# A change to a kernel

A Trainium2 kernel in raw Bass. Each change is traced through the code before it is run; then its result is given, and at the end why.

## The inputs

From the reference program:

~~~python
kernel_name = 'mk_macaron_d1_jaxref_r8_33ab12'
_drawn_inputs = setup_inputs
def setup_inputs(seed: int=0):
    np.random.seed(seed)
    _w = jnp.asarray
    def _L0_attn_setup():
        import jax, jax.numpy as jnp
        import numpy as np
        B, N, D = (4, 512, 128)
        EPS = 1e-05
        key = jax.random.key(seed)
        kx, kq, kk, kv, ka, kg, ko = jax.random.split(key, 7)
        s = D ** (-0.5)
        return {'x': jax.random.normal(kx, (B, N, D), dtype=jnp.float32), 'gamma': jnp.ones((D,), dtype=jnp.float32), 'wq': jax.random.normal(kq, (D, D), dtype=jnp.float32) * s, 'wk': jax.random.normal(kk, (D, D), dtype=jnp.float32) * s, 'wv': jax.random.normal(kv, (D, D), dtype=jnp.float32) * s, 'wa': jax.random.normal(ka, (D, 2 * D), dtype=jnp.float32) * s, 'wg': jax.random.normal(kg, (D, D), dtype=jnp.float32) * s, 'wo': jax.random.normal(ko, (D, D), dtype=jnp.float32) * s}
    _L0_attn_in = _L0_attn_setup()
    def _L0_ffn_setup():
        import jax, jax.numpy as jnp
        import numpy as np
        BLOCK = 16
        _GRID = jnp.array([0.0, 0.5, 1.0, 1.5, 2.0, 3.0, 4.0, 6.0], dtype=jnp.float32)
        _MID = jnp.array([0.25, 0.75, 1.25, 1.75, 2.5, 3.5, 5.0], dtype=jnp.float32)
        def fp4_quant_dequant(x):
            shape = x.shape
            xb = x.reshape(shape[:-1] + (shape[-1] // BLOCK, BLOCK))
            scale = jnp.max(jnp.abs(xb), axis=-1, keepdims=True) / 6.0
            scale = jnp.maximum(scale, jnp.float32(1e-12))
            xn = xb / scale
            idx = jnp.searchsorted(_MID, jnp.abs(xn))
            q = _GRID[idx] * jnp.sign(xn) * scale
            return q.reshape(shape)
        def fp4_linear(x, w):
            xq = fp4_quant_dequant(x)
            wq = fp4_quant_dequant(w)
            return jnp.einsum('bsk,nk->bsn', xq, wq)
        key = jax.random.key(seed)
        k1, k2, k3, k4 = jax.random.split(key, 4)
        H, I = (128, 352)
        x = jax.random.normal(k1, (4, 512, H), dtype=jnp.float32)
        w_gate = jax.random.normal(k2, (I, H), dtype=jnp.float32) * 0.02
        w_up = jax.random.normal(k3, (I, H), dtype=jnp.float32) * 0.02
        w_down = jax.random.normal(k4, (H, I), dtype=jnp.float32) * 0.02
        return {'x': x, 'w_gate': w_gate, 'w_up': w_up, 'w_down': w_down}
    _L0_ffn_in = _L0_ffn_setup()
    _d = {'L0_attn_x': _L0_attn_in['x'], 'L0_attn_gamma': _L0_attn_in['gamma'], 'L0_attn_wq': _L0_attn_in['wq'], 'L0_attn_wk': _L0_attn_in['wk'], 'L0_attn_wv': _L0_attn_in['wv'], 'L0_attn_wa': _L0_attn_in['wa'], 'L0_attn_wg': _L0_attn_in['wg'], 'L0_attn_wo': _L0_attn_in['wo'], 'L0_ffn_w_gate': _L0_ffn_in['w_gate'], 'L0_ffn_w_up': _L0_ffn_in['w_up'], 'L0_ffn_w_down': _L0_ffn_in['w_down']}
    _x0 = _d['L0_attn_x']
    _d['L0_attn_x'] = jax.random.normal(jax.random.fold_in(jax.random.key(seed), 1), (8, 256, 128), dtype=_x0.dtype)
    del _x0
    return _d
def setup_inputs(seed=0):
    import zlib
    import numpy as np
    out = dict(_drawn_inputs(seed))
    spreads = {'L0_attn_gamma': (1.0, 0.2)}
    factors = {'L0_ffn_w_gate': 4.936, 'L0_ffn_w_up': 4.626, 'L0_ffn_w_down': 4.722}
    for name, (base, spread) in spreads.items():
        noise = np.random.default_rng([zlib.crc32(name.encode()), seed]).standard_normal(out[name].shape)
        drawn = base * np.exp(spread * noise) if base else spread * noise
        out[name] = jnp.asarray(drawn.astype(out[name].dtype))
    for name, factor in factors.items():
        out[name] = (out[name] * factor).astype(out[name].dtype)
    return out
~~~

## The kernel

This version passes the check below. Parts that the changes do not touch are left out, as marked.

~~~python
from contextlib import ExitStack
import concourse.bass as bass
import numpy as np
from concourse import mybir
ALU = mybir.AluOpType
ACT = mybir.ActivationFunctionType
AX = mybir.AxisListType
F32 = mybir.dt.float32
BF16 = mybir.dt.bfloat16
I32 = mybir.dt.int32
P = 128
BANK = 512
# ... lines 13 to 22 left out
def wait(eng, sem, value):
    if isinstance(value, int) and value <= 0:
        return
    eng.wait_ge(sem, value)
def macaron(nc, x, gamma, wq, wk, wv, wa, wg, wo, w_gate, w_up, w_down, out):
    B, N, D = x.shape
    I = w_gate.shape[0]
    assert D == P and N == 2 * P
    TILES = B * N // P
    PAIRS = TILES // 2
    PD = 2 * D
    PI = 2 * I
    QC = PD + PI
    QB = QC // BLOCK
    CH = [(c, min(P, I - c)) for c in range(0, I, P)]
    NCH = len(CH)
    GU_COLS = 2 * NCH * D
    W_COLS = GU_COLS + I
    REST = CH[-1][1]
    LOADS = 4
    TL = TILES // LOADS
    CHUNK = BANK
# ... lines 45 to 52 stand in the diff
    with ExitStack() as ctx:
        def sb(name, shape, dt=F32):
            return ctx.enter_context(nc.sbuf_tensor(name, shape, dt))
        def sem(name):
            return ctx.enter_context(nc.semaphore(name))
        psum = ctx.enter_context(nc.psum_tensor("psum", [P, 8, BANK], F32))
        x_tok = sb("x_tok", [P, TILES, D])
        ident = sb("ident", [P, P])
# ... lines 61 to 77 left out
        proj_w = sb("proj_w", [P, 6, D])
# ... lines 79 to 87 left out
        q_in = sb("q_in", [P, 2, QC])
# ... lines 89 to 91 left out
        q_val = sb("q_val", [P, 2, QC])
        q_round = sb("q_round", [P, 2, QC])
        q_fp4 = sb("q_fp4", [P, 2, QC])
        pre_T = sb("pre_T", [P, AHEAD, PD])
        xh_T = sb("xh_T", [P, 2, 2, NCH + 1, P])
        silu = sb("silu", [P, 2, 2, I])
        L = B * N
        a_T = sb("a_T", [P, 2, PD])
        a_sq = sb("a_sq", [P, 2, 2, N])
        real_abs = sb("real_abs", [P, L])
        qk = sb("qk", [P, 2, 2, N])
        gate = sb("gate", [P, 2, N])
        q_gate = sb("q_gate", [P, L])
        kv = sb("kv", [P, L])
        side = sb("side", [P, L], BF16)
        y_half = sb("y_half", [P, L])
        radius = sb("radius", [P, L])
# ... lines 109 to 112 left out
        cosine = sb("cosine", [P, L])
# ... lines 114 to 124 stand in the diff
        wd_in = sem("wd_in")
# ... lines 126 to 143 left out
        w_turned = sem("w_turned")
        w_ready = sem("w_ready")
        stated = sem("stated")
        varied = sem("varied")
        pair_stated = sem("pair_stated")
        pair_varied = sem("pair_varied")
        norm_squared = sem("norm_squared")
        mean_turned = sem("mean_turned")
# ... lines 152 to 157 left out
        q_squared = sem("q_squared")
        q_added = sem("q_added")
        q_rounded = sem("q_rounded")
        q_fp4ed = sem("q_fp4ed")
        q_turned = sem("q_turned")
        q_T_ready = sem("q_T_ready")
        gate_done = sem("gate_done")
        up_done = sem("up_done")
        silu_ready = sem("silu_ready")
        hid_ready = sem("hid_ready")
        down_ready = sem("down_ready")
        ffn_added = sem("ffn_added")
# ... lines 170 to 178 stand in the diff
        gate_ready = sem("gate_ready")
        kv_ready = sem("kv_ready")
        side_ready = sem("side_ready")
        radius2_ready = sem("radius2_ready")
        q_gate_ready = sem("q_gate_ready")
        y_half_ready = sem("y_half_ready")
# ... lines 185 to 208 left out
        y_ready = sem("y_ready")
        attn_out = sem("attn_out")
        attn_added = sem("attn_added")
# ... lines 212 to 229 stand in the diff
            return ap.rearrange("p (b k) -> p b k", k=BLOCK)
# ... lines 231 to 234 left out
        def _(sp):
# ... lines 236 to 246 left out
            for i in range(PAIRS):
                sp.wait_ge(ffn_added, pair_of(1, i) + 1)
                sp.dma_start(out_v[:, 2 * i:2 * i + 2, :], x_tok[:, 2 * i:2 * i + 2, :]).then_inc(out_done, 16)
            sp.wait_ge(out_done, 16 * PAIRS)
# ... lines 251 to 274 stand in the diff
                    return pre_T[:, j, t * P:(t + 1) * P]
# ... lines 276 to 282 stand in the diff
                nc.tensor.matmul(psum[:, GATE, 0:I], x_T(j, t), gate_T[:, :], start=True, stop=True).then_inc(gate_done, 1)
            def up_mm(f, j):
                wait(pe, hid_ready, pair_of(f, j))
                if f > 0 and j == 0:
                    pe.wait_ge(attn_added, 2)
                for t in range(2):
# ... lines 289 to 295 stand in the diff
                for t in range(2):
                    for c, (at, n) in enumerate(CH):
                        mm = nc.tensor.matmul(psum[:, DN, t * D:(t + 1) * D], xh_T[0:n, s % 2, t, c, :], down_T[0:n, c, :],
                                              start=(c == 0), stop=(c == NCH - 1))
                mm.then_inc(down_ready, 1)
            def turn_down_weights():
                pe.wait_ge(w_fp4ed, 2)
                for c, (at, n) in enumerate(CH):
                    mm = nc.tensor.transpose(psum[0:n, DN, c * P:(c + 1) * P],
                                             w_raw[:, GU_COLS + at:GU_COLS + at + n], ident[:, :])
# ... lines 306 to 333 stand in the diff
                for t in range(CHUNK_TILES):
                    at = c * CHUNK + t * P
                    mm = nc.tensor.matmul(psum[:, OUT[c], t * D:(t + 1) * D], y_out[:, at:at + P], wo_sb[:, :],
# ... lines 337 to 360 stand in the diff
                for c, (at, n) in enumerate(CH):
                    mm = nc.tensor.transpose(psum[:, (GATE, UP)[m], at:at + n],
                                             w_raw[0:n, (m * NCH + c) * D:(m * NCH + c + 1) * D], ident[0:n, 0:n])
                mm.then_inc(w_turned, 1)
            turn_batch(0, 0)
            pe.wait_ge(w_ready, 2)
            gate_mm(0, 0, 0)
            gate_mm(0, 0, 1)
            up_mm(0, 0)
            turn_batch(0, 1)
            turn_down_weights()
# ... lines 372 to 389 stand in the diff
            project_out(2)
            gate_mm(1, 0, 0)
# ... lines 392 to 402 stand in the diff
        def _(act):
            def square_weights(n, a, b):
                act.wait_ge(w_valued, n)
                nc.scalar.activation(w_sq[:, a:b], w_raw[:, a:b], ACT.Square, scale=SQUARE_SCALE).then_inc(w_squared, 1)
            def turned_weights():
# ... lines 408 to 410 left out
                nc.scalar.copy(up_T[:, :], psum[:, UP, 0:I]).then_inc(w_ready, 1)
            def down_weights():
                act.wait_ge(w_turned, 3)
# ... lines 414 to 452 stand in the diff
                wait(act, hid_ready, pair_of(f, j) - 1)
# ... lines 454 to 519 stand in the diff
                                     ).then_inc(radius_ready, 1)
            act.wait_ge(consts, 4)
            for c in range(CHUNKS):
                at = slice(c * CHUNK, (c + 1) * CHUNK)
# ... lines 524 to 538 left out
            for c in range(CHUNKS):
                at = slice(c * CHUNK, (c + 1) * CHUNK)
                act.wait_ge(frac_ready, c + 1)
                nc.scalar.activation(cosine[:, at], turns[:, at], ACT.Abs).then_inc(abs_ready, 1)
                nc.scalar.activation(sine[:, at], turns[:, at], ACT.Sin, scale=float(2 * np.pi)).then_inc(sin_ready, 1)
# ... lines 544 to 561 stand in the diff
            def layer_norm_scale(f, c):
                n = CHUNK_TILES
                at = slice(c * n, (c + 1) * n)
                turned = f * CHUNKS + c + 1
# ... lines 566 to 575 left out
            def value(q, slot, lo, hi):
                n = (hi - lo) // BLOCK
                pool.wait_ge(q_inverse, q + 1)
                nc.gpsimd.tensor_tensor(blocks(q_val[:, slot, lo:hi]), blocks(q_in[:, slot, lo:hi]),
# ... lines 580 to 587 stand in the diff
                at, slot = slice(2 * i, 2 * i + 2), i % 2
                pool.wait_ge(pair_varied, 2 * i + 2)
                nc.gpsimd.tensor_scalar(pair_sq[:, slot, :], pair_mean_var[:, slot, :, 1], D + EPS, EPS * EPS,
                                        ALU.mult, ALU.add).then_inc(norm_squared, 1)
                nc.gpsimd.tensor_copy(mean[:, at], pair_mean_var[:, slot, :, 0]).then_inc(norm_ready, 1)
# ... lines 593 to 619 stand in the diff
# ... lines 620 to 623 left out
            nc.gpsimd.affine_select(out=ident[:, :], in_=ident[:, :], compare_op=ALU.not_equal, fill=1.0,
# ... lines 625 to 642 stand in the diff
                pool.wait_ge(tangent_ready, c + 1)
                nc.gpsimd.tensor_tensor(y_half[:, at], kv[:, at], sine[:, at], ALU.mult).then_inc(kv_sined, 1)
            def sine_back(c):
                at = slice(c * CHUNK, (c + 1) * CHUNK)
# ... lines 647 to 654 left out
# ... lines 655 to 667 stand in the diff
        def _(dve):
            nc.vector.memset(w_raw[REST:P, (NCH - 1) * D:NCH * D], 0.0).then_inc(w_pad, 1)
            nc.vector.memset(w_raw[REST:P, (2 * NCH - 1) * D:2 * NCH * D], 0.0).then_inc(w_pad, 1)
            def chunk_stats(f, c):
                done = f * CHUNKS + c
                wait(dve, varied, done * CHUNK_TILES)
                for t in range(CHUNK_TILES):
                    nc.vector.bn_stats(stats[:, t, :], x_tok[:, c * CHUNK_TILES + t, :]).then_inc(stated, 1)
# ... lines 676 to 684 left out
            def scales(q, slot, lo, hi):
                a, b = lo // BLOCK, hi // BLOCK
                if lo < PD:
                    dve.wait_ge(x_normed, scales.x_tiles[q])
                block_amax(q_amax[:, slot, a:b], q_in[:, slot, lo:hi]).then_inc(q_amaxed, 1)
                dve.wait_ge(q_amaxed, q + 1)
                wait(dve, q_fp4ed, q - 1)
                nc.vector.tensor_scalar(q_inv[:, slot, a:b], q_amax[:, slot, a:b], 4 * SIXTH * TIE_DOWN,
                                        4 * SCALE_MIN * TIE_DOWN, ALU.mult, ALU.max).then_inc(q_scaled, 1)
                nc.vector.tensor_scalar(q_nscale[:, slot, a:b], q_amax[:, slot, a:b], -4 * SIXTH, -4 * SCALE_MIN,
                                        ALU.mult, ALU.min).then_inc(q_scaled, 1)
                dve.wait_ge(q_scaled, 2 * q + 1)
# ... lines 697 to 724 stand in the diff
                dve.wait_ge(down_ready, pair_of(f, j) + 1)
                nc.vector.scalar_tensor_tensor(out=at, in0=down_ps, scalar=0.5, in1=at, op0=ALU.mult, op1=ALU.add
                                               ).then_inc(ffn_added, 1)
            def attn_stats(i):
                dve.wait_ge(ffn_added, i + 1)
                for t in range(2):
                    nc.vector.bn_stats(stats[:, t, :], x_tok[:, 2 * i + t, :]).then_inc(pair_stated, 1)
                for t in range(2):
# ... lines 733 to 762 stand in the diff
# ... lines 763 to 784 left out
            def norm_a(i):
                dve.wait_ge(norm_ready, 2 * (CHUNKS + i + 1))
                for t in range(2):
                    tile = 2 * i + t
# ... lines 789 to 806 stand in the diff
# ... lines 807 to 809 left out
# ... lines 810 to 839 stand in the diff
                dve.wait_ge(radius_ready, c + 1)
                nc.vector.scalar_tensor_tensor(out=denom[:, at], in0=real_abs[:, at], scalar=2.0, in1=psum[:, HIGH[c], :],
                                               op0=ALU.mult, op1=ALU.add).then_inc(denom_ready, 1)
# ... lines 843 to 918 left out
            batch_scales(1, 1)
# ... lines 920 to 926 stand in the diff
# ... lines 927 to 944 left out
~~~

## The check

Each version is built for the chip and then run in the instruction-level simulator with its race detector on. The run must end, and the outputs must be finite and agree with the reference within bounds. A version can fail by a data race, a semaphore race, a deadlock, NaN or inf, wrong values, a read of memory that it has not written, or a refusal by the build. The simulator fills memory that was never written with NaN and refuses most reads of bytes that still belong to an earlier tile.

## Change 1, to the kernel above

~~~diff
--- before.py
+++ after.py
@@ -45,8 +45,9 @@
     CHUNKS = B * N // CHUNK
     CHUNK_TILES = CHUNK // P
     AHEAD = 4
-    BATCHES = AHEAD // 2
-    ROUNDS = BATCHES + PAIRS
+    BATCHES = (((0, 1), (1, 1), (2, 2)), ((0, 2), (2, 2)))
+    FIRST_ROUND = (0, len(BATCHES[0]) + PAIRS)
+    ROUNDS = FIRST_ROUND[1] + len(BATCHES[1]) + PAIRS
     LAG = 3
     x_v = x.rearrange("b (s p) d -> p (b s) d", p=P)
     out_v = out.rearrange("b (s p) d -> p (b s) d", p=P)
@@ -114,11 +115,13 @@
         sine = sb("sine", [P, L])
         a_norm = tangent
         y_out = kv
-        GATE, UP, TT, SQ, DN, XB, YB = 0, 1, 3, 4, 5, 6, 7
-        SQUARES = ((SQ, SQ), (SQ, YB))
+        GATE, UP, TT, SQ, DN = 0, 1, 3, 5, 7
         up_ps = psum[:, UP:UP + 2, 0:I]
         down_ps = psum[:, DN, 0:PD].rearrange("p (t d) -> p t d", d=D)
-        LOW, HIGH = (3, 1, 0, 7), (4, 2, 5, 6)
+        sq_ps = psum[:, SQ:SQ + 2, :].rearrange("p b n -> p (b n)").bitcast(I32)
+        A_RI, A_QK, A_VG = (0, 6), (1, 3), (2, 4)
+        A_XT = 5
+        LOW, HIGH = (3, 1, 0, 4), (5, 2, 7, 6)
         OUT = HIGH
         x_in = [sem(f"x_in{n}") for n in range(LOADS)]
         w_in = sem("w_in")
@@ -170,9 +173,7 @@
         a_normed = sem("a_normed")
         a_turned = sem("a_turned")
         a_T_ready = sem("a_T_ready")
-        ri_done = sem("ri_done")
-        qk_done = sem("qk_done")
-        vg_done = sem("vg_done")
+        projected = sem("projected")
         a_squared = sem("a_squared")
         real_ready = sem("real_ready")
         qk_copied = sem("qk_copied")
@@ -212,18 +213,17 @@
         def pair_of(f, j):
             return f * PAIRS + j
         def batch(f, b):
-            return f * ROUNDS + b
+            return FIRST_ROUND[f] + b
         def round_of(f, s):
-            return f * ROUNDS + BATCHES + s
-        def parts(q):
-            f, r = divmod(q, ROUNDS)
-            return f * (BATCHES + 2 * PAIRS) + (r if r < BATCHES else 2 * r - BATCHES)
+            return FIRST_ROUND[f] + len(BATCHES[f]) + s
+        def round_of_x(f, j):
+            if j >= AHEAD:
+                return round_of(f, j - AHEAD)
+            return batch(f, [first <= j < first + n for first, n in BATCHES[f]].index(True))
         def cols_of(s):
             return (0 if s + AHEAD < PAIRS else PD), QC
-        def half_of(s, h):
-            lo, hi = cols_of(s)
-            mid = (lo + hi) // 2
-            return (lo, mid) if h == 0 else (mid, hi)
+        def q_slot(f, s):
+            return (len(BATCHES[f]) + s) % 2
         def norm_count(f, j):
             return 2 * (j // 2 + 1) + f * 2 * (CHUNKS + PAIRS)
         def blocks(ap):
@@ -251,24 +251,25 @@
         @block.tensor
         def _(pe):
             def turn_batch(f, b):
-                q = batch(f, b)
+                q, (first, n) = batch(f, b), BATCHES[f][b]
                 pe.wait_ge(q_fp4ed, q + 1)
-                wait(pe, q_T_ready, parts(q))
-                if f > 0 and b == 0:
-                    pe.wait_ge(y_ready, 1)
-                for n in range(4):
-                    mm = nc.tensor.transpose(psum[:, TT, n * P:(n + 1) * P], q_fp4[:, b, n * D:(n + 1) * D], ident[:, :])
+                wait(pe, q_T_ready, q)
+                if f > 0:
+                    pe.wait_ge(y_ready, (1, 4)[b])
+                for k in range(2 * n):
+                    mm = nc.tensor.transpose(psum[:, TT + b % 2, k * P:(k + 1) * P], q_fp4[:, b % 2, k * D:(k + 1) * D],
+                                             ident[:, :])
                 mm.then_inc(q_turned, 1)
-            def turn(f, s, t):
-                q, slot = round_of(f, s), s % 2
-                if t == 0:
-                    pe.wait_ge(q_fp4ed, q + 1)
-                pe.wait_ge(q_T_ready, parts(q) + t)
-                if s + AHEAD < PAIRS:
-                    nc.tensor.transpose(psum[:, TT, NCH * P:(NCH + 1) * P], q_fp4[:, slot, t * D:(t + 1) * D], ident[:, :])
-                for c, (at, n) in enumerate(CH):
-                    mm = nc.tensor.transpose(psum[0:n, TT, c * P:(c + 1) * P],
-                                             q_fp4[:, slot, PD + t * I + at:PD + t * I + at + n], ident[:, :])
+            def turn(f, s):
+                q, slot = round_of(f, s), q_slot(f, s)
+                pe.wait_ge(q_fp4ed, q + 1)
+                pe.wait_ge(q_T_ready, q)
+                for t in range(2):
+                    if s + AHEAD < PAIRS:
+                        nc.tensor.transpose(psum[:, TT + t, NCH * P:(NCH + 1) * P], q_fp4[:, slot, t * D:(t + 1) * D], ident[:, :])
+                    for c, (at, n) in enumerate(CH):
+                        mm = nc.tensor.transpose(psum[0:n, TT + t, c * P:(c + 1) * P],
+                                                 q_fp4[:, slot, PD + t * I + at:PD + t * I + at + n], ident[:, :])
                 mm.then_inc(q_turned, 1)
             def x_T(j, t):
                 if j < AHEAD:
@@ -276,7 +277,7 @@
                 return xh_T[:, j % 2, t, NCH, :]
             def gate_mm(f, j, t):
                 if t == 0:
-                    pe.wait_ge(q_T_ready, parts((batch(f, j // 2) if j < AHEAD else round_of(f, j - AHEAD)) + 1))
+                    pe.wait_ge(q_T_ready, round_of_x(f, j) + 1)
                     if f > 0 and j == 0:
                         pe.wait_ge(y_ready, 3)
                 wait(pe, silu_ready, 2 * pair_of(f, j) + t)
@@ -289,7 +290,7 @@
                     mm = nc.tensor.matmul(psum[:, UP + t, 0:I], x_T(j, t), up_T[:, :], start=True, stop=True)
                 mm.then_inc(up_done, 1)
             def down_mm(f, s):
-                pe.wait_ge(q_T_ready, parts(round_of(f, s) + 1))
+                pe.wait_ge(q_T_ready, round_of(f, s) + 1)
                 wait(pe, ffn_added, pair_of(f, s))
                 if f > 0 and s == 0:
                     pe.wait_ge(attn_added, 3)
@@ -306,28 +307,30 @@
                 mm.then_inc(w_turned, 1)
             def turn_a(i):
                 pe.wait_ge(a_normed, 2 * i + 2)
-                wait(pe, qk_copied, i)
+                if i == 0:
+                    pe.wait_ge(q_rounded, FIRST_ROUND[1])
+                wait(pe, a_T_ready, i)
                 for t in range(2):
                     at = (2 * i + t) * D
-                    mm = nc.tensor.transpose(psum[:, XB, t * P:(t + 1) * P], a_norm[:, at:at + D], ident[:, :])
+                    mm = nc.tensor.transpose(psum[:, A_XT, t * P:(t + 1) * P], a_norm[:, at:at + D], ident[:, :])
                 mm.then_inc(a_turned, 1)
-            def project(i, bank, w, done):
-                for half in range(2):
-                    mm = nc.tensor.matmul(psum[:, bank, half * N:(half + 1) * N], proj_w[:, w + half, :],
-                                          a_T[:, i % 2, :], start=True, stop=True)
-                mm.then_inc(done, 1)
-            def project_ri(i):
+            def project(i):
+                slot = i % 2
+                pe.wait_ge(a_T_ready, i + 1)
                 if i == 0:
                     pe.wait_ge(proj_ready, 1)
-                pe.wait_ge(a_T_ready, i + 1)
-                wait(pe, kv_ready, i)
-                project(i, YB, 0, ri_done)
-            def project_qk(i):
-                pe.wait_ge(a_T_ready, i + 1)
-                project(i, XB, 2, qk_done)
-            def project_vg(i):
-                pe.wait_ge(y_half_ready, i + 1)
-                project(i, YB, 4, vg_done)
+                    pe.wait_ge(hid_ready, PAIRS)
+                    pe.wait_ge(silu_ready, 2 * PAIRS)
+                if i == 1:
+                    pe.wait_ge(q_T_ready, FIRST_ROUND[1])
+                wait(pe, a_squared, i - 1)
+                wait(pe, y_half_ready, i - 1)
+                wait(pe, gate_ready, i - 1)
+                wait(pe, kv_ready, i - 1)
+                for bank, half, w in ((A_RI, 0, 0), (A_RI, 1, 1), (A_QK, 0, 2), (A_QK, 1, 3), (A_VG, 0, 4), (A_VG, 1, 5)):
+                    mm = nc.tensor.matmul(psum[:, bank[slot], half * N:(half + 1) * N], proj_w[:, w, :],
+                                          a_T[:, slot, :], start=True, stop=True)
+                mm.then_inc(projected, 1)
             def project_out(c):
                 pe.wait_ge(y_ready, c + 1)
                 pe.wait_ge(scanned, 2 * c + 2)
@@ -337,24 +340,17 @@
                                           start=True, stop=True)
                 mm.then_inc(attn_out, 1)
             def ffn_step(f, s):
-                heads = f == 0
-                if s + LAG < PAIRS:
-                    gate_mm(f, s + LAG, 0)
-                turn(f, s, 0)
-                if s + LAG < PAIRS:
-                    gate_mm(f, s + LAG, 1)
-                turn(f, s, 1)
-                if heads and s >= 3:
-                    project_ri(s - 3)
-                if s + LAG < PAIRS:
-                    up_mm(f, s + LAG)
-                if heads and s >= 3:
-                    project_qk(s - 3)
+                if f == 0 and s == PAIRS - 1:
+                    turn_a(0)
+                turn(f, s)
+                if f == 0 and s == PAIRS - 1:
+                    project(0)
+                if s + 3 < PAIRS:
+                    gate_mm(f, s + 3, 1)
+                    up_mm(f, s + 3)
                 down_mm(f, s)
-                if heads and s >= 3:
-                    project_vg(s - 3)
-                if heads and s >= 2:
-                    turn_a(s - 2)
+                if s + 4 < PAIRS:
+                    gate_mm(f, s + 4, 0)
             pe.wait_ge(ident_ready, 1)
             pe.wait_ge(w_fp4ed, 1)
             for m in range(2):
@@ -372,18 +368,22 @@
             gate_mm(0, 1, 0)
             gate_mm(0, 1, 1)
             up_mm(0, 1)
-            pe.wait_ge(w_ready, 4)
+            turn_batch(0, 2)
             gate_mm(0, 2, 0)
             gate_mm(0, 2, 1)
             up_mm(0, 2)
+            gate_mm(0, 3, 0)
+            pe.wait_ge(w_ready, 4)
             for s in range(PAIRS):
                 ffn_step(0, s)
-            for i in range(PAIRS - 3, PAIRS):
-                project_ri(i)
-                project_qk(i)
-                project_vg(i)
+            turn_a(1)
+            for i in range(1, PAIRS):
                 if i + 1 < PAIRS:
                     turn_a(i + 1)
+                project(i)
+            pe.wait_ge(kv_ready, PAIRS)
+            pe.wait_ge(gate_ready, PAIRS)
+            pe.wait_ge(qk_copied, PAIRS)
             project_out(0)
             project_out(1)
             turn_batch(1, 0)
@@ -392,11 +392,14 @@
             gate_mm(1, 0, 1)
             up_mm(1, 0)
             project_out(3)
+            gate_mm(1, 1, 0)
+            gate_mm(1, 1, 1)
+            up_mm(1, 1)
             turn_batch(1, 1)
-            for j in range(1, 3):
-                gate_mm(1, j, 0)
-                gate_mm(1, j, 1)
-                up_mm(1, j)
+            gate_mm(1, 2, 0)
+            gate_mm(1, 2, 1)
+            up_mm(1, 2)
+            gate_mm(1, 3, 0)
             for s in range(PAIRS):
                 ffn_step(1, s)
         @block.scalar
@@ -414,39 +417,36 @@
                 nc.scalar.copy(down_T[:, 0:NCH - 1, :], psum[:, DN, 0:(NCH - 1) * P].rearrange("p (c n) -> p c n", n=D)
                                ).then_inc(w_ready, 1)
                 nc.scalar.copy(down_T[0:REST, NCH - 1, :], psum[0:REST, DN, (NCH - 1) * P:NCH * P]).then_inc(w_ready, 1)
-            def norm_x(f, j, at):
+            def norm_x(f, j, slot, at):
                 act.wait_ge(norm_ready, norm_count(f, j))
                 for t in range(2):
                     tile = 2 * j + t
-                    nc.scalar.activation(q_in[:, at[0], at[1] + t * D:at[1] + (t + 1) * D], x_tok[:, tile, :], ACT.Identity,
+                    nc.scalar.activation(q_in[:, slot, at + t * D:at + (t + 1) * D], x_tok[:, tile, :], ACT.Identity,
                                          scale=norm_scale[:, tile:tile + 1], bias=norm_shift[:, tile:tile + 1]
                                          ).then_inc(x_normed, 1)
             def square_batch(f, b):
-                q = batch(f, b)
+                q, n = batch(f, b), BATCHES[f][b][1] * PD
                 act.wait_ge(q_valued, q + 1)
-                wait(act, q_rounded, parts(q))
+                wait(act, q_rounded, q - 1)
                 if f > 0:
-                    act.wait_ge(attn_added, 1)
-                nc.scalar.activation(psum[:, SQ, :].bitcast(I32), q_val[:, b, 0:CHUNK], ACT.Square,
+                    act.wait_ge(attn_added, (1, 4)[b])
+                nc.scalar.activation(sq_ps[:, b % 2 * CHUNK:b % 2 * CHUNK + n], q_val[:, b % 2, 0:n], ACT.Square,
                                      scale=FOURTH_SCALE).then_inc(q_squared, 1)
-            def square(f, s, h):
-                q, (lo, hi), bank = round_of(f, s), half_of(s, h), SQUARES[f][h]
+            def square(f, s):
+                q, (lo, hi) = round_of(f, s), cols_of(s)
                 act.wait_ge(q_valued, q + 1)
-                if f == 0 or s == 0:
-                    act.wait_ge(q_rounded, parts(q) + (h if f == 0 else 0))
-                else:
-                    act.wait_ge(q_rounded, parts(q) + h - 1)
-                if f > 0 and s == 0 and h == 1:
-                    act.wait_ge(y_ready, CHUNKS)
-                nc.scalar.activation(psum[:, bank, 0:hi - lo].bitcast(I32), q_val[:, s % 2, lo:hi], ACT.Square,
+                act.wait_ge(q_rounded, q)
+                nc.scalar.activation(sq_ps[:, lo:hi], q_val[:, q_slot(f, s), lo:hi], ACT.Square,
                                      scale=FOURTH_SCALE).then_inc(q_squared, 1)
             def copy_batch(f, b):
-                act.wait_ge(q_turned, parts(batch(f, b)) + 1)
-                nc.scalar.copy(pre_T[:, 2 * b:2 * b + 2, :].rearrange("p j n -> p (j n)"), psum[:, TT, :]).then_inc(q_T_ready, 1)
-            def copy(f, s, t):
-                act.wait_ge(q_turned, parts(round_of(f, s)) + t + 1)
+                first, n = BATCHES[f][b]
+                act.wait_ge(q_turned, batch(f, b) + 1)
+                nc.scalar.copy(pre_T[:, first:first + n, :].rearrange("p j n -> p (j n)"), psum[:, TT + b % 2, 0:n * PD]
+                               ).then_inc(q_T_ready, 1)
+            def copy(f, s):
+                act.wait_ge(q_turned, round_of(f, s) + 1)
                 n = NCH + 1 if s + AHEAD < PAIRS else NCH
-                nc.scalar.copy(xh_T[:, s % 2, t, 0:n, :].rearrange("p c k -> p (c k)"), psum[:, TT, 0:n * P]
+                nc.scalar.copy(xh_T[:, s % 2, :, 0:n, :].rearrange("p t c k -> p t (c k)"), psum[:, TT:TT + 2, 0:n * P]
                                ).then_inc(q_T_ready, 1)
             def silu_gate(f, j, t):
                 act.wait_ge(gate_done, 2 * pair_of(f, j) + t + 1)
@@ -454,66 +454,75 @@
                 nc.scalar.activation(silu[:, j % 2, t, :], psum[:, GATE, 0:I], ACT.Silu).then_inc(silu_ready, 1)
             def copy_a(i):
                 act.wait_ge(a_turned, i + 1)
-                wait(act, vg_done, i - 1)
-                nc.scalar.copy(a_T[:, i % 2, :], psum[:, XB, 0:PD]).then_inc(a_T_ready, 1)
-            def square_a(i):
-                act.wait_ge(ri_done, i + 1)
-                wait(act, radius2_ready, i - 1)
-                nc.scalar.activation(a_sq[:, i % 2, :, :].rearrange("p h n -> p (h n)"), psum[:, YB, :],
-                                     ACT.Square).then_inc(a_squared, 1)
-            def copy_qk(i):
-                act.wait_ge(qk_done, i + 1)
+                wait(act, projected, i - 1)
+                nc.scalar.copy(a_T[:, i % 2, :], psum[:, A_XT, 0:PD]).then_inc(a_T_ready, 1)
+            def take(i):
+                slot = i % 2
+                act.wait_ge(projected, i + 1)
                 wait(act, kv_ready, i - 1)
                 wait(act, q_gate_ready, i - 1)
-                nc.scalar.copy(qk[:, i % 2, :, :].rearrange("p h n -> p (h n)"), psum[:, XB, :]).then_inc(qk_copied, 1)
-            def gate_a(i):
-                act.wait_ge(vg_done, i + 1)
-                nc.scalar.activation(gate[:, i % 2, :], psum[:, YB, N:2 * N], ACT.Silu).then_inc(gate_ready, 1)
+                wait(act, radius2_ready, i - 1)
+                nc.scalar.copy(qk[:, slot, :, :].rearrange("p h n -> p (h n)"), psum[:, A_QK[slot], :]).then_inc(qk_copied, 1)
+                nc.scalar.activation(a_sq[:, slot, :, :].rearrange("p h n -> p (h n)"), psum[:, A_RI[slot], :],
+                                     ACT.Square).then_inc(a_squared, 1)
+                nc.scalar.activation(gate[:, slot, :], psum[:, A_VG[slot], N:2 * N], ACT.Silu).then_inc(gate_ready, 1)
+            def norm_later(f, s):
+                if s + AHEAD < PAIRS:
+                    norm_x(f, s + AHEAD, q_slot(f, s), 0)
             def ffn_step(f, s):
-                heads = f == 0
-                for t in range(2):
-                    if s + LAG < PAIRS:
-                        silu_gate(f, s + LAG, t)
-                    if 0 <= s < PAIRS:
-                        copy(f, s, t)
-                if heads and s >= 3:
-                    square_a(s - 3)
-                if 0 <= s + 1 < PAIRS:
-                    square(f, s + 1, 1)
-                if s + LAG + AHEAD < PAIRS:
-                    norm_x(f, s + LAG + AHEAD, ((s + LAG) % 2, 0))
-                if heads and s >= 3:
-                    copy_qk(s - 3)
-                if 0 <= s + 2 < PAIRS:
-                    square(f, s + 2, 0)
-                if heads and s >= 3:
-                    gate_a(s - 3)
-                if heads and 2 <= s < PAIRS + 2:
-                    copy_a(s - 2)
+                if f == 0 and s == PAIRS - 1:
+                    copy_a(0)
+                copy(f, s)
+                if s + 3 < PAIRS:
+                    silu_gate(f, s + 3, 1)
+                if s + 2 < PAIRS:
+                    square(f, s + 2)
+                norm_later(f, s + 4)
+                if s + 4 < PAIRS:
+                    silu_gate(f, s + 4, 0)
             act.dma_start(w_raw[:, 0:(NCH - 1) * D].rearrange("p (c k) -> p c k", k=D),
                           w_gate[0:(NCH - 1) * P, :].rearrange("(c p) k -> p c k", p=P)).then_inc(w_in, 16)
             act.dma_start(w_raw[0:REST, (NCH - 1) * D:NCH * D], w_gate[(NCH - 1) * P:I, :]).then_inc(w_in, 16)
             act.dma_start(w_raw[:, GU_COLS:W_COLS], w_down).then_inc(wd_in, 16)
             act.wait_ge(warm_zero, 1)
             nc.scalar.activation(warm[:, :], warm[:, :], ACT.Silu)
-            norm_x(0, 0, (0, 0))
-            norm_x(0, 1, (0, PD))
+            norm_x(0, 0, 0, 0)
+            norm_x(0, 1, 1, 0)
             square_weights(1, 0, GU_COLS)
             square_batch(0, 0)
             turned_weights()
             copy_batch(0, 0)
-            norm_x(0, 2, (1, 0))
-            norm_x(0, 3, (1, PD))
             square_batch(0, 1)
-            ffn_step(0, -3)
+            silu_gate(0, 0, 0)
+            silu_gate(0, 0, 1)
+            copy_batch(0, 1)
             square_weights(2, GU_COLS, W_COLS)
-            copy_batch(0, 1)
+            norm_x(0, 2, 0, 0)
+            norm_x(0, 3, 0, PD)
             down_weights()
-            for s in range(-2, PAIRS + 3):
+            square_batch(0, 2)
+            silu_gate(0, 1, 0)
+            silu_gate(0, 1, 1)
+            copy_batch(0, 2)
+            norm_later(0, 0)
+            norm_later(0, 1)
+            square(0, 0)
+            silu_gate(0, 2, 0)
+            silu_gate(0, 2, 1)
+            norm_later(0, 2)
+            square(0, 1)
+            silu_gate(0, 3, 0)
+            norm_later(0, 3)
+            for s in range(PAIRS):
                 ffn_step(0, s)
+            take(0)
+            copy_a(1)
+            for i in range(1, PAIRS):
+                if i + 1 < PAIRS:
+                    copy_a(i + 1)
+                take(i)
             act.wait_ge(kv_ready, PAIRS)
             act.wait_ge(ffn_added, PAIRS)
-            act.wait_ge(q_rounded, parts(ROUNDS))
             for c in range(CHUNKS):
                 act.wait_ge(radius2_ready, 2 * c + 2)
                 nc.scalar.activation(psum[:, HIGH[c], :], radius[:, c * CHUNK:(c + 1) * CHUNK], ACT.Sqrt
@@ -544,18 +553,28 @@
                 act.wait_ge(abs_ready, c + 1)
                 nc.scalar.activation(psum[:, LOW[c], :], cosine[:, at], ACT.Sin, scale=float(-2 * np.pi),
                                      bias=half_pi[:, 0:1]).then_inc(cos_ready, 1)
-            norm_x(1, 0, (0, 0))
-            norm_x(1, 1, (0, PD))
+            norm_x(1, 0, 0, 0)
+            norm_x(1, 1, 0, PD)
             square_batch(1, 0)
             copy_batch(1, 0)
-            norm_x(1, 2, (1, 0))
-            norm_x(1, 3, (1, PD))
-            square_batch(1, 1)
+            norm_x(1, 2, 1, 0)
+            norm_x(1, 3, 1, PD)
             silu_gate(1, 0, 0)
             silu_gate(1, 0, 1)
+            norm_later(1, 0)
+            square_batch(1, 1)
+            silu_gate(1, 1, 0)
+            silu_gate(1, 1, 1)
             copy_batch(1, 1)
-            norm_x(1, AHEAD, (0, 0))
-            for s in range(-2, PAIRS):
+            norm_later(1, 1)
+            square(1, 0)
+            silu_gate(1, 2, 0)
+            silu_gate(1, 2, 1)
+            norm_later(1, 2)
+            square(1, 1)
+            silu_gate(1, 3, 0)
+            norm_later(1, 3)
+            for s in range(PAIRS):
                 ffn_step(1, s)
         @block.gpsimd
         def _(pool):
@@ -580,8 +599,8 @@
                                         spread(q_inv[:, slot, lo // BLOCK:hi // BLOCK], n), ALU.mult).then_inc(q_valued, 1)
             def fp4(q, slot, lo, hi):
                 n = (hi - lo) // BLOCK
-                pool.wait_ge(q_rounded, parts(q + 1))
-                wait(pool, q_turned, parts(q - 1))
+                pool.wait_ge(q_rounded, q + 1)
+                wait(pool, q_turned, q - 1)
                 nc.gpsimd.tensor_tensor(blocks(q_fp4[:, slot, lo:hi]), blocks(q_round[:, slot, lo:hi]),
                                         spread(q_nscale[:, slot, lo // BLOCK:hi // BLOCK], n), ALU.mult).then_inc(q_fp4ed, 1)
             def attn_norm_scale(i):
@@ -593,27 +612,17 @@
                 pool.wait_ge(norm_squared, CHUNKS + i + 1)
                 nc.gpsimd.tensor_tensor(norm_scale[:, at], pair_sq[:, slot, :], minus_half[:, 0:2], ALU.pow
                                         ).then_inc(norm_ready, 1)
-            def gate_q(i):
-                pool.wait_ge(qk_copied, i + 1)
-                pool.wait_ge(gate_ready, i + 1)
-                nc.gpsimd.tensor_tensor(q_gate[:, i * N:(i + 1) * N], qk[:, i % 2, 0, :], gate[:, i % 2, :], ALU.mult
-                                        ).then_inc(q_gate_ready, 1)
-            def add_squares(i):
-                pool.wait_ge(a_squared, i + 1)
-                nc.gpsimd.tensor_tensor(radius[:, i * N:(i + 1) * N], a_sq[:, i % 2, 0, :], a_sq[:, i % 2, 1, :], ALU.add
-                                        ).then_inc(radius2_ready, 1)
+            def value_batch(f, b):
+                value(batch(f, b), b % 2, 0, BATCHES[f][b][1] * PD)
+            def fp4_batch(f, b):
+                fp4(batch(f, b), b % 2, 0, BATCHES[f][b][1] * PD)
             def ffn_step(f, d):
-                heads = f == 0
-                if heads and d >= 6:
-                    gate_q(d - 6)
+                if 1 <= d <= PAIRS:
+                    fp4(round_of(f, d - 1), q_slot(f, d - 1), *cols_of(d - 1))
+                if f == 0 and 4 <= d:
+                    attn_norm_scale(d - 4)
                 if d < PAIRS:
-                    value(round_of(f, d), d % 2, *cols_of(d))
-                if heads and 5 <= d < PAIRS + 5:
-                    add_squares(d - 5)
-                if 1 <= d <= PAIRS:
-                    fp4(round_of(f, d - 1), (d - 1) % 2, *cols_of(d - 1))
-                if heads and 3 <= d < PAIRS + 3:
-                    attn_norm_scale(d - 3)
+                    value(round_of(f, d), q_slot(f, d), *cols_of(d))
             nc.gpsimd.memset(warm[:, :], 0.0).then_inc(warm_zero, 1)
             nc.gpsimd.memset(ident[:, :], 0.0).then_inc(ident_zero, 1)
             nc.gpsimd.memset(minus_half[:, :], -0.5).then_inc(consts, 1)
@@ -625,18 +634,29 @@
                                     base=0, pattern=[[-1, P]], channel_multiplier=1).then_inc(ident_ready, 1)
             pool.wait_ge(consts, 1)
             layer_norm_scale(0, 0)
-            value(batch(0, 0), 0, 0, CHUNK)
+            value_batch(0, 0)
+            value_batch(0, 1)
+            fp4_batch(0, 0)
             layer_norm_scale(0, 1)
-            fp4(batch(0, 0), 0, 0, CHUNK)
-            value(batch(0, 1), 1, 0, CHUNK)
+            fp4_batch(0, 1)
+            value_batch(0, 2)
             for c in range(2, CHUNKS):
                 layer_norm_scale(0, c)
-            fp4(batch(0, 1), 1, 0, CHUNK)
+            fp4_batch(0, 2)
             pool.wait_ge(gamma_in, 16)
             nc.gpsimd.tensor_scalar(gamma_s[:, :], gamma_col[:, :], float(np.float32(np.sqrt(D))), None, ALU.mult
                                     ).then_inc(gamma_ready, 1)
-            for d in range(PAIRS + 6):
+            for d in range(PAIRS + 4):
                 ffn_step(0, d)
+            for i in range(PAIRS):
+                at, slot = slice(i * N, (i + 1) * N), i % 2
+                pool.wait_ge(a_squared, i + 1)
+                nc.gpsimd.tensor_tensor(radius[:, at], a_sq[:, slot, 0, :], a_sq[:, slot, 1, :], ALU.add
+                                        ).then_inc(radius2_ready, 1)
+                pool.wait_ge(qk_copied, i + 1)
+                pool.wait_ge(gate_ready, i + 1)
+                nc.gpsimd.tensor_tensor(q_gate[:, at], qk[:, slot, 0, :], gate[:, slot, :], ALU.mult
+                                        ).then_inc(q_gate_ready, 1)
             def sine_kv(c):
                 at = slice(c * CHUNK, (c + 1) * CHUNK)
                 pool.wait_ge(sin_ready, c + 1)
@@ -655,13 +675,13 @@
             layer_norm_scale(1, 0)
             sine_back(2)
             sine_back(3)
-            value(batch(1, 0), 0, 0, CHUNK)
+            value_batch(1, 0)
             layer_norm_scale(1, 1)
-            fp4(batch(1, 0), 0, 0, CHUNK)
-            value(batch(1, 1), 1, 0, CHUNK)
+            fp4_batch(1, 0)
             layer_norm_scale(1, 2)
-            fp4(batch(1, 1), 1, 0, CHUNK)
+            value_batch(1, 1)
             layer_norm_scale(1, 3)
+            fp4_batch(1, 1)
             for d in range(PAIRS + 1):
                 ffn_step(1, d)
         @block.vector
@@ -697,28 +717,25 @@
                 nc.vector.reciprocal(q_inv[:, slot, a:b], q_inv[:, slot, a:b]).then_inc(q_inverse, 1)
             scales.x_tiles = {}
             for f in range(2):
-                for b in range(BATCHES):
-                    scales.x_tiles[batch(f, b)] = 2 * pair_of(f, 2 * b + 2)
+                for b, (first, n) in enumerate(BATCHES[f]):
+                    scales.x_tiles[batch(f, b)] = 2 * pair_of(f, first + n)
                 for s in range(PAIRS - AHEAD):
                     scales.x_tiles[round_of(f, s)] = 2 * pair_of(f, s + AHEAD + 1)
-            def rounding(q, part, slot, lo, hi, bank):
-                sq = psum[:, bank, 0:hi - lo].bitcast(I32)
-                dve.wait_ge(q_squared, part + 1)
+            def rounding(q, slot, lo, hi, sq):
+                dve.wait_ge(q_squared, q + 1)
                 wait(dve, q_fp4ed, q - 1)
                 round_add(q_round[:, slot, lo:hi], sq, q_val[:, slot, lo:hi], MAGIC / 4).then_inc(q_added, 1)
-                dve.wait_ge(q_added, part + 1)
+                dve.wait_ge(q_added, q + 1)
                 round_subtract(q_round[:, slot, lo:hi], sq, MAGIC / 4).then_inc(q_rounded, 1)
             def batch_scales(f, b):
-                scales(batch(f, b), b, 0, CHUNK)
+                scales(batch(f, b), b % 2, 0, BATCHES[f][b][1] * PD)
             def batch_rounding(f, b):
-                rounding(batch(f, b), parts(batch(f, b)), b, 0, CHUNK, SQ)
-            def half_rounding(f, s, h):
-                q = round_of(f, s)
-                rounding(q, parts(q) + h, s % 2, *half_of(s, h), SQUARES[f][h])
+                n = BATCHES[f][b][1] * PD
+                rounding(batch(f, b), b % 2, 0, n, sq_ps[:, b % 2 * CHUNK:b % 2 * CHUNK + n])
             def hidden(f, j):
                 dve.wait_ge(silu_ready, 2 * pair_of(f, j) + 2)
                 dve.wait_ge(up_done, pair_of(f, j) + 1)
-                nc.vector.tensor_tensor(q_in[:, j % 2, PD:QC].rearrange("p (t n) -> p t n", t=2), silu[:, j % 2, :, :], up_ps,
+                nc.vector.tensor_tensor(q_in[:, q_slot(f, j), PD:QC].rearrange("p (t n) -> p t n", t=2), silu[:, j % 2, :, :], up_ps,
                                         ALU.mult).then_inc(hid_ready, 1)
             def leave(f, j):
                 at = x_tok[:, 2 * j:2 * j + 2, :]
@@ -733,30 +750,17 @@
                     dve.wait_ge(pair_stated, 2 * i + t + 1)
                     nc.vector.bn_aggr(pair_mean_var[:, i % 2, t, :], stats[:, t, :]).then_inc(pair_varied, 1)
             def ffn_step(f, d):
-                heads = f == 0 and d >= 5
                 if d < PAIRS:
                     hidden(f, d)
-                if f == 0 and d >= 6:
-                    kv_product(d - 6)
-                if d < PAIRS:
                     dve.wait_ge(hid_ready, pair_of(f, d) + 1)
-                    scales(round_of(f, d), d % 2, *cols_of(d))
+                    scales(round_of(f, d), q_slot(f, d), *cols_of(d))
+                if d >= 3:
+                    leave(f, d - 3)
                 if 1 <= d <= PAIRS:
-                    half_rounding(f, d - 1, 0)
-                if heads and d < PAIRS + 5:
-                    from_psum(d - 5)
-                if f == 0 and 4 <= d < PAIRS + 4:
-                    norm_a(d - 4)
-                if f == 0 and not heads and d >= 3:
-                    leave(f, d - 3)
+                    lo, hi = cols_of(d - 1)
+                    rounding(round_of(f, d - 1), q_slot(f, d - 1), lo, hi, sq_ps[:, lo:hi])
+                if f == 0 and d >= 3:
                     attn_stats(d - 3)
-                if 1 <= d <= PAIRS:
-                    half_rounding(f, d - 1, 1)
-                if heads and d < PAIRS + 3:
-                    leave(f, d - 3)
-                    attn_stats(d - 3)
-                if f > 0 and d >= 3:
-                    leave(f, d - 3)
             def weights(n, a, b):
                 ba, bb = a // BLOCK, b // BLOCK
                 w, amax, nscale, inv = w_raw[:, a:b], w_amax[:, ba:bb], w_nscale[:, ba:bb], w_inv[:, ba:bb]
@@ -789,18 +793,17 @@
                     nc.vector.tensor_scalar(a_norm[:, tile * D:(tile + 1) * D], x_tok[:, tile, :], mean[:, tile:tile + 1],
                                             norm_scale[:, tile:tile + 1], ALU.subtract, ALU.mult).then_inc(a_normed, 1)
             def from_psum(i):
-                at = slice(i * N, (i + 1) * N)
+                at, slot = slice(i * N, (i + 1) * N), i % 2
                 dve.wait_ge(a_squared, i + 1)
-                nc.vector.tensor_scalar(side[:, at], psum[:, YB, 0:N], 0.0, 0.5, ALU.is_ge, ALU.subtract
+                nc.vector.tensor_scalar(side[:, at], psum[:, A_RI[slot], 0:N], 0.0, 0.5, ALU.is_ge, ALU.subtract
                                         ).then_inc(side_ready, 1)
                 dve.wait_ge(side_ready, i + 1)
-                nc.vector.tensor_tensor(real_abs[:, at], side[:, at], psum[:, YB, 0:N], ALU.mult).then_inc(real_ready, 1)
-                nc.vector.tensor_tensor(y_half[:, at], side[:, at], psum[:, YB, N:2 * N], ALU.mult
+                nc.vector.tensor_tensor(real_abs[:, at], side[:, at], psum[:, A_RI[slot], 0:N], ALU.mult
+                                        ).then_inc(real_ready, 1)
+                nc.vector.tensor_tensor(y_half[:, at], side[:, at], psum[:, A_RI[slot], N:2 * N], ALU.mult
                                         ).then_inc(y_half_ready, 1)
-            def kv_product(i):
-                dve.wait_ge(qk_copied, i + 1)
                 dve.wait_ge(gate_ready, i + 1)
-                nc.vector.tensor_tensor(kv[:, i * N:(i + 1) * N], qk[:, i % 2, 1, :], psum[:, YB, 0:N], ALU.mult
+                nc.vector.tensor_tensor(kv[:, at], qk[:, slot, 1, :], psum[:, A_VG[slot], 0:N], ALU.mult
                                         ).then_inc(kv_ready, 1)
             w_amax_scale, w_value, w_add, w_subtract, w_fp4 = weights(1, 0, GU_COLS)
             dve.wait_ge(x_in[0], 16)
@@ -810,30 +813,45 @@
             w_amax_scale()
             w_value()
             batch_scales(0, 0)
+            batch_scales(0, 1)
             w_add()
             w_subtract()
             w_fp4()
             batch_rounding(0, 0)
+            batch_rounding(0, 1)
             w_amax_scale, w_value, w_add, w_subtract, w_fp4 = weights(2, GU_COLS, W_COLS)
             dve.wait_ge(x_in[1], 16)
             chunk_stats(0, 1)
             dve.wait_ge(wd_in, 16)
             w_amax_scale()
             w_value()
-            batch_scales(0, 1)
             for n in range(2, LOADS):
                 dve.wait_ge(x_in[n], 16)
                 chunk_stats(0, n)
-            batch_rounding(0, 1)
             w_add()
             w_subtract()
             w_fp4()
+            batch_scales(0, 2)
             dve.wait_ge(gamma_ready, 1)
             dve.wait_ge(proj_in, 16 * 6)
             nc.vector.tensor_scalar(proj_w[:, :, :], proj_raw[:, :, :], gamma_s[:, 0:1], None, ALU.mult
                                     ).then_inc(proj_ready, 1)
-            for d in range(PAIRS + 6):
+            batch_rounding(0, 2)
+            for d in range(PAIRS):
                 ffn_step(0, d)
+            norm_a(0)
+            norm_a(1)
+            ffn_step(0, PAIRS)
+            for i in range(2, 5):
+                norm_a(i)
+            ffn_step(0, PAIRS + 1)
+            norm_a(5)
+            ffn_step(0, PAIRS + 2)
+            norm_a(6)
+            from_psum(0)
+            norm_a(7)
+            for i in range(1, PAIRS):
+                from_psum(i)
             dve.wait_ge(real_ready, PAIRS)
             for c in range(CHUNKS):
                 at = slice(c * CHUNK, (c + 1) * CHUNK)
@@ -920,7 +938,7 @@
             add_attn(2)
             batch_rounding(1, 1)
             add_attn(3)
-            for d in range(PAIRS + LAG):
+            for d in range(PAIRS + 3):
                 ffn_step(1, d)
 _INS = ["L0_attn_x", "L0_attn_gamma", "L0_attn_wq", "L0_attn_wk", "L0_attn_wv", "L0_attn_wa", "L0_attn_wg", "L0_attn_wo",
         "L0_ffn_w_gate", "L0_ffn_w_up", "L0_ffn_w_down"]
~~~

### Trace

**1. Hunks in order.**
- `BATCHES` becomes per-f tuples; `FIRST_ROUND`=(0, 11), `ROUNDS`=21.
- PSUM map: GATE 0, UP 1-2, TT 3-4, SQ 5-6, DN 7; `sq_ps` spans banks 5-6; new `A_RI`, `A_QK`, `A_VG`, `A_XT`, `LOW`, `HIGH`.
- `projected` replaces `ri_done`, `qk_done`, `vg_done`.
- Helpers: `round_of_x` and `q_slot` are new; `parts` and `half_of` go.
- PE: `turn_batch`, `turn`, `turn_a`, `project`, `ffn_step` and the call order.
- ACT: whole-round `square` and `copy`, `take(i)`, a new order.
- Pool: batches of 1, 1 and 2 pairs; radius and gate products moved to the tail.
- DVE: whole-round `rounding`, merged `from_psum`, a new order, `PAIRS + 3`.

**2. Constants.** TILES=16, PAIRS=8, PD=256, I=352, QC=960. CH=(0,128),(128,128),(256,96), so NCH=3 and REST=96. For f=0, batches are q=0,1,2 and round s is q=3+s in slot q%2. For f=1, batches are q=11,12 and rounds are 13+s. Does q=10 (slot 0) followed by q=11 (slot 0) collide, since `fp4` waits only for `q_turned` 10? No: `norm_x(1, 0, ...)` lies behind the attention, which needs `project(0)`, issued on PE after `turn(0, 7)`.

**3. Start-up order.** `batch_scales(0, 1)` waits `x_normed` 4, and ACT issues both first `norm_x` before `square_weights(1, ...)`. `batch_rounding(0, 1)` waits `q_squared` 2. ACT reaches that after `copy_batch(0, 0)`, which needs `q_turned` 1, then `fp4_batch(0, 0)`, then `q_rounded` 1; DVE issues that rounding first. `square_weights(2, ...)` follows `copy_batch(0, 1)`, whose `fp4` needs `chunk_stats(0, 1)`, placed before `w_add`. No cycle here.

**4. q_in slots.** `norm_x(0, 2, 0, 0)` overwrites slot 0 after `square_batch(0, 0)` waited `q_valued` 1. `norm_later(0, 0)` writes slot 1 after `square_batch(0, 1)` waited `q_valued` 2. `hidden(0, 1)` writes slot 0 columns 256..959 after `batch_rounding(0, 2)` waited `q_squared` 3, itself after `q_valued` 3. Those waits close it.

**5. What bank 4 holds at the first `copy`.** Bank 4 was SQ and is now TT+1. The writes in f=0 are:
- `turn_batch(0, 0)`: bank 3, k=0..1, columns 0..255.
- `turn_batch(0, 1)`: bank 4, k=0..1, columns 0..255, because its n is 1.
- `turn_batch(0, 2)`: `TT + b % 2` = 3, k=0..3, all 512 columns of bank 3.
- `turn(0, 0)`, t=1, bank 4: columns 384..511 on 128 partitions (the NCH block), columns 0..255 on 128 partitions, and for c=2 `psum[0:n, TT + t, c * P:(c + 1) * P]` with n=96: columns 256..383 on partitions 0..95 only.

Then `copy(0, 0)` has n=NCH+1=4 and reads `psum[:, TT:TT + 2, 0:n * P]`, all 128 partitions. Partitions 96..127, columns 256..383 of bank 4 are read.

**6. Does another writer cover that block?** The weight transposes go to GATE, UP and DN (0, 1, 7); gate and up matmuls to 0, 1, 2; squares to 5 and 6. Slot-1 projections reach bank 4 only at `project(1)`, and `LOW[3]` later still. GpSimd cannot write PSUM, by the Trainium skill's PSUM page. The DVE start shows only `w_raw` memsets. In bank 3 the block is covered by `turn_batch(0, 2)`; in bank 4 by nothing printed. Before the change the single TT bank had been filled by the 512-column batch.

The PSUM page sets has_written bits per 32-partition quadrant. Partitions 96..127 form their own quadrant, untouched by a 96-row output.

**7. Is the read harmless?** `down_mm` uses `xh_T[0:n, ...]`, so rows 96..127 of chunk 2 never reach an output. The ACT copy still reads bytes that hold the simulator's NaN fill. The check names a read of unwritten memory as a failure by itself. The kernel elsewhere zeroes `w_raw[REST:P, ...]` and copies `psum[0:REST, DN, ...]` apart, around equally dead rows.

**8. Middle trips.** At s=0, `silu_gate(0, 3, 1)` feeds `hidden(0, 3)`; `up_mm(0, 3)` waits `hid_ready` 3, issued at d=2. `leave(0, 0)` at d=3 needs `down_mm(0, 0)`, behind that `up_mm`. This progresses.

**9. Projection tail.** `project(0)` takes banks 0, 1, 2 after `hid_ready` 8 and `silu_ready` 16. `project(1)` takes 6, 3, 4 after `q_T_ready` 11. `kv` lost its `qk_copied` wait. It waits `gate_ready`, raised by the third ACT instruction of `take`, after the copy; ACT is strict FIFO by the same page. That alone is no claim about completion, so a small doubt stays.

**10. f=1 tail.** `square_batch(1, 1)` waits `attn_added` `(1, 4)[b]` = 4, since bank 6 is `OUT[3]`. DVE's unchanged order is `add_attn(2)`, `batch_rounding(1, 1)`, `add_attn(3)`. That rounding waits `q_squared` 13, which only `square_batch(1, 1)` raises as the thirteenth increment. Does `add_attn` raise one increment per chunk? Its body is left out, but the waits fit: `up_mm` (bank 2, `OUT[1]`) waits 2 and `down_mm` (bank 7, `OUT[2]`) waits 3. The fourth then lies behind the blocked rounding: a cycle between ACT and DVE, much later in the run.

**11. Weighing.** Two faults stand. The unwritten block of bank 4 is read at the first `copy(0, 0)`, on every schedule, in the first FFN. The ACT/DVE cycle arises after the attention and would stop the run if the read were tolerated because its rows are dead. The earlier one is expected to be reported: a read of never-written PSUM.

Verdict before the run: it reads memory that it has not written, or goes out of bounds (chance of passing: 5 in 100).

### Result

The version deadlocked.

~~~text
DeadlockException: Deadlock detected!
simulate(): machine quiescent with 18 timeline(s) still parked — deadlock:
  Core 0: DVE waits for PL, PL waits for DVE.
  Core 0: DVE is stuck at I-1478 (EventSemaphore, just before kernel.py:837): gamma_ready (Sem112) is 0 and must be >= 1. PL I-1134 (TensorScalarPtr, kernel.py:647) would add 1, but comes 2 instructions after I-1131, where PL is stuck.
  Core 0: PL is stuck at I-1131 (EventSemaphore, just before kernel.py:604): q_rounded (Sem140) is 2 and must be >= 3. DVE I-1484 (TensorScalarPtr, kernel.py:704) would add 1, but comes 4 instructions after I-1478, where DVE is stuck; 18 more instructions would add to it.
  Core 0: ACT is stuck at I-718 (TensorCopy, ker
~~~

## Trying a fix

DVE waits for `gamma_ready` 1 (line 837) and Pool, inside `fp4` (line 604), for `q_rounded` 3; the ACT entry is cut. Two roundings gave `q_rounded` 2; the third is `batch_rounding(0, 2)`, which the change put behind DVE's gamma wait. Pool scales gamma only after `fp4_batch(0, 2)`, which needs that rounding. Either order could move; moving the rounding up leaves Pool's order alone. The same slip stands at `batch_rounding(1, 1)`: it needs `square_batch(1, 1)`, whose wait for `attn_added` 4 likely needs the later `add_attn(3)`. Bank 6 is `OUT[3]`, so the wait must stay and DVE's order change. The read in trace step 5 is also real: bank 4, partitions 96 to 127, columns 256 to 383 need a first write before `copy(0, 0)`.

~~~diff
--- before.py
+++ after.py
@@ -689,4 +689,5 @@
             nc.vector.memset(w_raw[REST:P, (NCH - 1) * D:NCH * D], 0.0).then_inc(w_pad, 1)
             nc.vector.memset(w_raw[REST:P, (2 * NCH - 1) * D:2 * NCH * D], 0.0).then_inc(w_pad, 1)
+            nc.vector.memset(psum[REST:P, TT + 1, (NCH - 1) * P:NCH * P], 0.0)
             def chunk_stats(f, c):
                 done = f * CHUNKS + c
@@ -833,9 +834,9 @@
             w_fp4()
             batch_scales(0, 2)
+            batch_rounding(0, 2)
             dve.wait_ge(gamma_ready, 1)
             dve.wait_ge(proj_in, 16 * 6)
             nc.vector.tensor_scalar(proj_w[:, :, :], proj_raw[:, :, :], gamma_s[:, 0:1], None, ALU.mult
                                     ).then_inc(proj_ready, 1)
-            batch_rounding(0, 2)
             for d in range(PAIRS):
                 ffn_step(0, d)
@@ -937,6 +938,6 @@
             batch_scales(1, 1)
             add_attn(2)
+            add_attn(3)
             batch_rounding(1, 1)
-            add_attn(3)
             for d in range(PAIRS + 3):
                 ffn_step(1, d)
~~~

`batch_rounding(0, 2)` needs only `square_batch(0, 2)`, whose inputs precede it, so Pool then reaches gamma. `add_attn(3)` needs `project_out(3)`, which waits for nothing from the moved rounding. The memset adds no count and precedes the DVE roundings that lead to every bank 4 transpose. Left-out bodies of `add_attn` and the later attention are the main risk, together with a race in the new projection tail. The traced waits there close, so passing is more likely than not. Chance of passing: 77 in 100.

The patched version passed the check.

The run confirms that the patched version passes in the simulator; it was not run on a chip. The reordering at `batch_rounding(0, 2)` cures the cycle; the `proj_w` product now comes after that rounding. Pool's gamma product could instead move ahead of `fp4_batch(0, 2)`. The `add_attn(3)` swap, which rests on a left-out body, and the memset were not tested alone. "Needs only `square_batch(0, 2)`" is false: `rounding` also has `wait(dve, q_fp4ed, q - 1)`.

## Why change 1 failed

The deciding rule comes from the code and the message: a wait holds back everything behind it on its own queue, so two queues stop for good when each holds, behind its wait, the increment that the other needs.

Before the change, the last batch of the first FFN was `batch_rounding(0, 1)`, and it stood ahead of DVE's gamma wait. Pool's order, with the gamma product after the last batch's `fp4`, was therefore safe.

The Trainium skill's page on debugging hangs names an unsatisfiable set of semaphore waits as a usual cause, so a chip would hang too.

The trace in hindsight. Step 3 went wrong. It followed batches 0 and 1 and `square_weights(2, ...)`, then wrote "No cycle here" without tracing q=2, though the diff prints both sides. Listing what stands before each increment would have closed the loop.

Step 11 therefore ranked wrongly. `copy(0, 0)` needs `q_turned` 4, which lies behind batch 2, so the failing run never reached the read of step 5.

The later cycle of step 10, which rests on the left-out body of `add_attn`, was not reached either. The patched version writes the block of bank 4 first and issues `add_attn(3)` ahead of `batch_rounding(1, 1)`; it passed with both, but no run shows either fault by itself.

To carry over. When a change moves or adds a step behind a wait on one engine, list for every increment that wait needs what stands ahead of it on the other engine. Do this for each batch, the last included.
